# A change to a kernel

A Trainium2 kernel in raw Bass. Each change is traced through the code before it is run; then its result is given, and at the end why.

## The inputs

From the reference program:

~~~python
kernel_name = 'mk_vit_tower_cls_d1_tok_img768_r4_6041c1'
~~~

The reference program's inputs, by name, type and shape:

~~~text
x: float32 [32, 3, 112, 112]
cls_tok: float32 [1, 1, 192]
L0_tok_pl_w: float32 [192, 3, 16, 16]
L0_tok_pl_b: float32 [192]
L0_tok_pl_dw: float32 [192, 1, 3, 3]
L0_tok_pl_pw: float32 [192, 192, 1, 1]
L0_tok_pl_pwb: float32 [192]
L0_tok_pg_w1: float32 [192, 768, 1, 1]
L0_tok_pg_b1: float32 [192]
L0_tok_pg_dw: float32 [192, 1, 3, 3]
L0_tok_pg_pw: float32 [192, 192, 1, 1]
L0_tok_pg_pwb: float32 [192]
L0_tok_pg_w2: float32 [192, 192, 1, 1]
L0_tok_pg_b2: float32 [192]
L0_tok_alpha: float32 [1, 192, 1, 1]
L0_tok_f1_dw: float32 [192, 1, 3, 3]
L0_tok_f1_pw: float32 [192, 192, 1, 1]
L0_tok_f1_pwb: float32 [192]
L0_tok_f2_dw: float32 [192, 1, 3, 3]
L0_tok_f2_pw: float32 [192, 192, 1, 1]
L0_tok_f2_pwb: float32 [192]
L0_tok_f3_dw: float32 [192, 1, 3, 3]
L0_tok_f3_pw: float32 [192, 192, 1, 1]
L0_tok_f3_pwb: float32 [192]
L0_tok_ln_g: float32 [192]
L0_tok_ln_b: float32 [192]
L0_tok_cls: float32 [1, 1, 192]
L0_attn_w_qkv: float32 [192, 576]
L0_attn_w_out: float32 [192, 192]
L0_ffn_moe0_W1: float32 [192, 768]
L0_ffn_moe0_b1: float32 [768]
L0_ffn_moe0_W2: float32 [768, 192]
L0_ffn_moe0_b2: float32 [192]
L0_ffn_A1_W: float32 [5, 192, 768]
L0_ffn_A1_b: float32 [5, 768]
L0_ffn_A2_W: float32 [5, 768, 192]
L0_ffn_A2_b: float32 [5, 192]
L0_ffn_G_W: float32 [6, 192, 2]
L0_ffn_mids: int32 [64]
~~~

## The kernel

This version passes the check below. Parts that the changes do not touch are left out, as marked.

~~~python
from contextlib import ExitStack
import numpy as np
import concourse.bass as bass
from concourse import mybir
from concourse.alu_op_type import AluOpType as ALU
F32 = mybir.dt.float32
ACT = mybir.ActivationFunctionType
AXX = mybir.AxisListType.X
B, CIN, IMG, PATCH, D = 32, 3, 112, 16, 192
G = IMG // PATCH
NTOK = G * G
S = NTOK + 2
# ... lines 13 to 15 left out
DA, DB = 128, D - 128
NCH, CI = 4, 8
CT = NTOK * CI
NPAIR = NCH // 2
HD = D // 2
NH, DH = 12, 16
HP = NH // 2
NG, GI = 8, 4
NT = B // 2
ROWS = 64
NMAIN = S - 6
# ... lines 27 to 42 left out
LAYERS = ("loc", "g", "w2", "f1", "f2", "f3")
LW = 2 * D + 128
def vit_tower(nc, x, plw, w1k, had, pww, vec, bcw, cst, wqk, wout, mw1, mw2, a1, a2, gw, out_main, out_cls, h2x):
    ctx = ExitStack()
    with ctx:
        def sb(name, cols, parts=128):
            return ctx.enter_context(nc.sbuf_tensor(name, [parts, cols], F32))
        def sem(name):
            return ctx.enter_context(nc.semaphore(name))
        xreg = sb("xreg", NCH * KC * CT)
        wereg = sb("wereg", 2 * GI * HP * S)
        hadreg = sb("hadreg", CIN * 2 * D + 2 * PIX)
        gelreg = sb("gelreg", 2 * NCH * CT)
        dwreg = sb("dwreg", 2 * NCH * CT)
        mixreg = sb("mixreg", 2 * NCH * CT)
        locreg = sb("locreg", 12 * CT)
        g2reg = sb("g2reg", 6 * CT)
        cureg = sb("cureg", 6 * CT)
        tapreg = sb("tapreg", 6 * CT)
# ... lines 62 to 66 left out
        PW = sb("PW", len(LAYERS) * LW)
# ... lines 68 to 72 left out
        WE = wereg[:, 0:KC * 2 * D].rearrange("p (k n) -> p k n", k=KC)
# ... lines 74 to 76 left out
        DWA = dwreg[:, :].rearrange("p (b c n) -> p b c n", b=2, c=NCH)
        GM = mixreg[:, 0:NCH * CT].rearrange("p (c n) -> p c n", c=NCH)
        DWM = mixreg[:, NCH * CT:2 * NCH * CT].rearrange("p (c n) -> p c n", c=NCH)
        def six(reg, i=0):
            return reg[:, i * 6 * CT:(i + 1) * 6 * CT].rearrange("p (u n) -> p u n", u=6)
# ... lines 82 to 96 left out
        HE = [g2reg[:, i * HC * 2 * HD:(i + 1) * HC * 2 * HD].rearrange("p (c r n) -> p c r n", c=HC, r=2)
              for i in range(2)]
        low = locreg[:, 6 * CT:12 * CT]
        HIDT = low[:, 0:HC * GI * ROWS].rearrange("p (c i j) -> p c i j", c=HC, i=GI)
        KV = low[:, HC * GI * ROWS:HC * GI * ROWS + GI * 2 * HP * 17].rearrange("p (i h d) -> p i h d", i=GI, d=17)
# ... lines 102 to 128 left out
        PSUM = ctx.enter_context(nc.psum_tensor("PSUM", [128, 8, 512], F32))
# ... lines 130 to 133 left out
        acc_done = sem("acc_done")
        acc_read = sem("acc_read")
        centre = sem("centre")
        tap = sem("tap")
        fused = sem("fused")
        tanh_done, gate_step = sem("tanh_done"), sem("gate_step")
        d3_zero, d3_ready, t3_ready = sem("d3_zero"), sem("d3_ready"), sem("t3_ready")
# ... lines 141 to 155 left out
        pt_done, pt_lo, pt_hi, av_done, rden, o_ready = (
            sem("pt_done"), sem("pt_lo"), sem("pt_hi"), sem("av_done"), sem("rden"), sem("o_ready"))
        ot_done, ot_ready, proj_done, h2_ready, h2b_ready = (
            sem("ot_done"), sem("ot_ready"), sem("proj_done"), sem("h2_ready"), sem("h2b_ready"))
        t2_done, x2_ready, tok_ready = sem("t2_done"), sem("x2_ready"), sem("tok_ready")
        f1_done, gelu_done, f2_done, y_ready, y_free = (
            sem("f1_done"), sem("gelu_done"), sem("f2_done"), sem("y_ready"), sem("y_free"))
        h2x_stored, hc_loaded, gate_done, gate_max, gate_exp, gate_dve = (
            sem("h2x_stored"), sem("hc_loaded"), sem("gate_done"), sem("gate_max"), sem("gate_exp"), sem("gate_dve"))
# ... lines 165 to 172 stand in the diff
        for st in STEPS:
            first_unit[st] = _n
            _n += UNITS[st[0]]
        NUNITS = _n
        LAST = first_unit[STEPS[-1]]
        LAST_BANKS = (6, 7, 6, 7)
        DW = [("dw", 0), ("dw", 1), ("dw", 2), ("dw", 3), ("f1", 0), ("f1", 1), ("f2", 0), ("f2", 1), ("f3", 0), ("f3", 1)]
        dw_at = {b: i for i, b in enumerate(DW)}
        def on_pe(b):
            return ("p" + b[0][1:], b[1]) in STEPS
        def batch_units(b):
            kind, i = b
            if kind == "dw":
                return [(GA[:, 0, i, :], DWA[:, 0, i, :], "dw_loc"), (GA[:, 1, i, :], DWA[:, 1, i, :], "dw_g"),
                        (GM[:, i, :], DWM[:, i, :], "dw_mixed")]
            units = (2 * i, 2 * i + 1) if on_pe(b) else (2 * i, 2 * i + 1, 4 + i)
            return [(CUR[:, u, :], TAP[:, u, :], kind + ("_P" if u >= 4 else "_A")) for u in units]
        def centres_done(b):
            return sum(len(batch_units(c)) for c in DW[:dw_at[b] + 1])
        def taps_done(b):
            return 8 * centres_done(b)
# ... lines 194 to 199 left out
        nfused = {("w2", 0): 3, ("w2", 1): 6, ("f2", 0): 9, ("f2", 1): 12}
        def units_of_pair(i):
            return (2 * i, 2 * i + 1, 4 + i)
        def bank_of(n):
            return n % 8 if n < LAST else LAST_BANKS[n - LAST]
        def bank(n, cols, parts=slice(0, 128)):
            return PSUM[parts, bank_of(n), 0:cols]
        def times(g, k, c=0):
            return k * g + c
        def wait(eng, s, value):
            if not isinstance(value, int) or value > 0:
                eng.wait_ge(s, value)
        @block.sync
        def _(sp):
            sp.dma_start(HAD, had).then_inc(ld_had, 16)
            sp.dma_start(W1K, w1k).then_inc(ld_had, 16)
            sp.dma_start(WE[:, :, 0:DA], plw[:, :, 0:DA]).then_inc(ld_plw, 16)
            sp.dma_start(WE[:, :, 2 * DA:2 * DA + DB], plw[:, :, DA:D]).then_inc(ld_plw, 16)
# ... lines 218 to 230 left out
            sp.wait_ge(acc_done, first_unit[("p3", NPAIR - 1)] + 1)
# ... lines 232 to 251 left out
        def _(pe):
            def mm(out, lhsT, rhs, start, stop):
                return nc.tensor.matmul(out, lhsT, rhs, start=start, stop=stop)
            def free_bank(n):
                if 8 <= n < LAST:
                    pe.wait_ge(acc_read, n - 7)
                elif n >= LAST + 2:
                    pe.wait_ge(acc_read, n - 1)
            def haar_weights():
                pe.wait_ge(ld_had, 32)
                for j, (m, c0, nco) in enumerate(((0, 0, 2), (0, 2, 1), (1, 0, 2), (1, 2, 1))):
                    for h in range(2):
                        last = mm(bank(j, nco * D), HAD[:, h, m * 128:(m + 1) * 128],
                                  W1K[:, h, c0:c0 + nco, :], h == 0, h == 1)
                    last.then_inc(acc_done, 1)
            def embed(c):
                n = first_unit[("e", c)]
# ... lines 269 to 271 left out
                for j, w0 in enumerate((0, DA, 2 * DA)):
                    if c == 0 and j == 1:
                        pe.wait_ge(acc_read, 4)
                    free_bank(n + j)
                    for k in range(KC):
                        last = mm(bank(n + j, CT), WE[:, k, w0:w0 + 128], X[:, c, k, :], k == 0, k == KC - 1)
                    last.then_inc(acc_done, 1)
            def pointwise(layer, i):
                w = LAYERS.index(layer) * LW
                wa, wb, wd = PW[:, w:w + D], PW[:, w + D:w + 2 * D], PW[:, w + 2 * D:w + 2 * D + 128]
                n = first_unit[(layer, i)]
                if layer in ("loc", "g"):
                    pe.wait_ge(tap, taps_done(("dw", 2 * i + 1)))
                    b = ("loc", "g").index(layer)
                    half = slice(DB * b, DB * b + DB)
                    a_in = [DWA[:, b, 2 * i + j, :] for j in range(2)]
                    b_in = [(half, DWM[half, 2 * i + j, :]) for j in range(2)]
                else:
                    if layer == "w2":
                        pe.wait_ge(acc_read, first_unit[("g", i)] + 3)
# ... lines 292 to 319 stand in the diff
                free_bank(n)
                pe.wait_ge(dg_ready, layer)
                if layer == 2:
                    pe.wait_ge(acc_read, first_unit[("f1", i)] + 3)
                else:
                    pe.wait_ge(fused, nfused[("w2" if layer == 1 else "f2", i)])
                src, acc = CUR[:, 4 + i, :], bank(n, CT)
                mm(acc, DG[:, layer - 1, 4, :], src, True, False)
                for j, (dy, dx) in enumerate(SHIFTS):
                    last = mm(shifted(acc, dy, dx, False), DG[:, layer - 1, (dy + 1) * 3 + dx + 1, :],
                              shifted(src, dy, dx, True), False, j == len(SHIFTS) - 1)
                last.then_inc(acc_done, 1)
            def f3_tiles(i, q):
                w = LAYERS.index("f3") * LW
                wa, wb = PW[:, w:w + D], PW[:, w + D:w + 2 * D]
                n = first_unit[("f3", i)]
                free_bank(n + q)
                pe.wait_ge(d3_ready, 2 * i + q // 2 + 1)
                pe.wait_ge(acc_read, first_unit[("p3", i)] + 1)
                for u in range(2):
                    t = 8 * i + 2 * q + u
                    half = slice(DB * (q // 2), DB * (q // 2) + DB)
                    at = (8 * i + 2 * (t % 4)) * ROWS
                    out = PSUM[:, bank_of(n + q), u * D:(u + 1) * D]
                    mm(out, D3A[:, 2 * t * ROWS:(2 * t + 2) * ROWS], wa, True, False)
                    last = mm(out, D3P[half, at:at + 2 * ROWS], wb[half, :], False, True)
                last.then_inc(acc_done, 1)
            def step(kind, i):
                if kind == "w":
                    haar_weights()
                elif kind == "e":
                    embed(i)
                elif kind == "f3":
                    for q in range(4):
                        f3_tiles(i, q)
# ... lines 355 to 361 stand in the diff
                step(*st)
            def halves(n, cols):
                return PSUM[0:HD, n, 0:2 * cols].rearrange("p (k n) -> p k n", k=2)
            def transpose_in(src, n):
                out = halves(n, 2 * 128)
                for u in range(2):
                    for k in range(2):
                        last = nc.tensor.transpose(out[:, k, u * 128:(u + 1) * 128],
                                                   src[:, u * D + k * HD:u * D + (k + 1) * HD], IDN)
# ... lines 371 to 379 left out
            def q_or_k(g, which):
# ... lines 381 to 384 left out
                for m in range(2):
                    for k in range(2):
                        last = mm(out[:, m, :], WQK[:, (k * 4 + which * 2 + m) * HD:(k * 4 + which * 2 + m + 1) * HD],
                                  XT[:, k * GI * S:(k + 1) * GI * S], k == 0, k == 1)
                last.then_inc((q_done, k_done)[which], 1)
            def kt(g):
# ... lines 391 to 393 left out
                for n in range(2):
                    for i in range(2):
                        for k in range(2):
                            last = nc.tensor.transpose(PSUM[:, 4 + n, i * D + k * HD:i * D + (k + 1) * HD],
                                                       KT2[:, k * GI + 2 * n + i, :, :], IDN[0:HD, 0:HD])
                    last.then_inc(kt_done, 1)
            def scores(g, u):
# ... lines 401 to 403 left out
                for k in range(2):
                    for e in range(2):
                        last = mm(PSUM[ROWS * e:ROWS * e + ROWS, 2 + k, 0:HP * S], QT[:, k, 2 * u + e, :],
                                  BD[:, k, 2 * u + e, :, :], True, True)
                last.then_inc(s_done, 1)
            def transpose_probs(g, u):
# ... lines 410 to 415 left out
                for a in range(HP):
                    last = nc.tensor.transpose(PSUM[:, 4 + a // 3, (a % 3) * 128:(a % 3 + 1) * 128],
                                               P[:, u, 2 * a:2 * a + 2, :], IDN)
                last.then_inc(pt_done, 1)
            def attend(g, u, ahead):
                wait(pe, pt_lo, times(g, 2, u + 1))
                wait(pe, pt_hi, times(g, 2, u + 1))
                if u == 0 and ahead:
                    wait(pe, q_ready, times(g, 1, 2))
                elif u == 0:
# ... lines 426 to 428 left out
                for a in range(HP):
                    for e in range(2):
                        last = mm(PSUM[ROWS * e:ROWS * e + ROWS, 0, a * 34:(a + 1) * 34],
                                  PT[:, a, ROWS * e:ROWS * e + ROWS], KV[:, 2 * u + e, 2 * a:2 * a + 2, :], True, True)
                last.then_inc(av_done, 1)
            def transpose_out(g, u, ahead):
                wait(pe, o_ready, times(g, 2, u + 1))
                if u == 0 and ahead:
                    wait(pe, k_ready, times(g, 1, 2))
                n = 1 - u
                for k in range(2):
                    last = nc.tensor.transpose(PSUM[0:HD, n, k * 128:(k + 1) * 128], OTOK[:, k * HD:(k + 1) * HD], IDN)
                last.then_inc(ot_done, 1)
            def project(g, u):
# ... lines 443 to 445 left out
                for k in range(2):
                    last = mm(PSUM[:, 1, 0:D], OT[:, k * 128:(k + 1) * 128], WOUT[:, k * D:(k + 1) * D], k == 0, k == 1)
                last.then_inc(proj_done, 1)
            def ffn_up(g, j):
# ... lines 450 to 452 left out
                elif j == 1:
# ... lines 454 to 457 left out
                for c in (2 * j, 2 * j + 1):
                    for k in range(2):
                        last = mm(PSUM[:, 6 + j % 2, (c % 2) * GI * NMAIN:(c % 2 + 1) * GI * NMAIN],
# ... lines 461 to 463 left out
            def ffn_down(g, u):
                if u == 0:
                    wait(pe, gelu_done, times(g, 3, 3))
                for c in range(HC):
                    last = mm(PSUM[:, 7, u * D:(u + 1) * D], HIDT[:, c, 2 * u:2 * u + 2, :],
                              MW2[:, c * D:(c + 1) * D], c == 0, c == HC - 1)
                if u == 1:
                    last.then_inc(f2_done, 1)
            def body(g, ahead, ffn, down):
                scores(g, 0)
                if ahead:
# ... lines 475 to 480 stand in the diff
                    f3_tiles(NPAIR - 1, 0)
                scores(g, 1)
# ... lines 483 to 488 stand in the diff
                    f3_tiles(NPAIR - 1, 1)
                transpose_probs(g, 0)
                if ahead:
                    q_or_k(g + 1, 1)
                attend(g, 0, ahead)
                transpose_probs(g, 1)
                if ffn:
                    ffn_up(g - 1, 2)
                else:
                    f3_tiles(NPAIR - 1, 2)
                transpose_out(g, 0, ahead)
                attend(g, 1, ahead)
                if ahead:
                    kt(g + 1)
                project(g, 0)
# ... lines 504 to 511 stand in the diff
            pe.wait_ge(ld_moe, 32)
            pe.wait_ge(acc_read, LAST)
            t1(0)
            q_or_k(0, 0)
            q_or_k(0, 1)
# ... lines 517 to 523 stand in the diff
            body(NG - 1, False, True, True)
            ffn_down(NG - 2, 1)
            t2(NG - 1)
            ffn_up(NG - 1, 0)
            ffn_up(NG - 1, 1)
            ffn_up(NG - 1, 2)
            pe.wait_ge(tok_ready, NG)
            pe.wait_ge(ld_gw, 16)
            gwv = GW[:, :].rearrange("p (k r a n) -> p k r a n", k=2, r=2, a=3)
            for r in range(2):
                for a in range(3):
                    for k in range(2):
                        last = mm(PSUM[B * a:B * a + B, 0, 2 * r:2 * r + 2], TOKv[:, k, r, a, :], gwv[:, k, r, a, :],
# ... lines 537 to 540 left out
            def second_layer(r):
# ... lines 542 to 545 left out
                for c in range(HC):
                    last = mm(PSUM[0:96, 0, r * D:(r + 1) * D], HE[0][:, c, r, :], a2v[:, c, 3 + r, :], c == 0, c == HC - 1)
                if r == 1:
                    last.then_inc(e2_done, 1)
            for n, (a, c0, c1) in enumerate(((0, 0, 6), (1, 0, 6), (2, 0, 6), (3, 0, 3), (3, 3, 6), (4, 0, 3), (4, 3, 6))):
# ... lines 551 to 554 left out
                for c in range(c0, c1):
                    for k in range(2):
                        rhs = TOKv[:, k, :, a, :] if a < 3 else TOKv[:, k, a - 3, :, :]
                        last = mm(PSUM[:, nb, (c - c0) * w:(c - c0 + 1) * w],
# ... lines 559 to 562 left out
                elif n in (4, 6):
                    second_layer(n // 2 - 2)
            pe.wait_ge(e1_read, 7)
            for r in range(2):
                for c in range(HC):
                    for a in range(3):
                        last = mm(PSUM[B * a:B * a + B, 3 + r, 0:D], HE[1][:, c, r, B * a:B * a + B],
                                  a2v[:, c, a, :], c == 0, c == HC - 1)
                last.then_inc(e2_done, 1)
        @block.scalar
# ... lines 573 to 580 stand in the diff
                    read(j)
                    src = bank(j, nco * D).rearrange("p (c o) -> p c o", o=D)
                    dst = WE[:, 2 * c0 + m:2 * (c0 + nco - 1) + m + 1:2, :]
                    nc.scalar.activation(dst[:, :, DA:2 * DA], src[:, :, 0:DA], ACT.Copy)
                    nc.scalar.activation(dst[:, :, 2 * DA + DB:], src[:, :, DA:D], ACT.Copy).then_inc(acc_read, 1)
            def embed_evict(c):
                n = first_unit[("e", c)]
                for j, (dst, bias) in enumerate(((GA[:, 0, c, :], "bias_loc"), (GA[:, 1, c, :], "bias_g"),
# ... lines 589 to 596 stand in the diff
                    part = "_P" if j == 2 else "_A"
                    p = (j == 2)
                    read(n + j)
                    src = bank(n + j, CT)
                    if layer == "loc":
                        nc.scalar.activation(LOC[:, u, :], src, ACT.Identity, bias=v("plb" + part))
                        if i == 0 and j == 0:
                            act.wait_ge(gate_step, 8)
                        nc.scalar.activation(LM[:, u, :], src, ACT.Identity, bias=TH[:, 8 + p:9 + p],
                                             scale=TH[:, 4 + p:5 + p]).then_inc(acc_read, 1)
                    elif layer == "g":
                        nc.scalar.activation(G2[:, u, :], src, ACT.Gelu, bias=v("pgb" + part)).then_inc(acc_read, 1)
                    elif layer == "w2":
                        nc.scalar.activation(CUR[:, u, :], src, ACT.Copy, scale=TH[:, 2 + p:3 + p]).then_inc(acc_read, 1)
                    else:
                        nc.scalar.activation(CUR[:, u, :], src, ACT.Relu, bias=v(layer + "b" + part)).then_inc(acc_read, 1)
            def by_image(src, dst):
                s = src.rearrange("p (t i) -> p i t", i=CI)
                d = dst.rearrange("p (i r) -> p i r", r=ROWS)
                nc.scalar.activation(d[:, :, 0:NMAIN], s[:, :, 4:NTOK], ACT.Copy)
                return nc.scalar.activation(d[:, :, NMAIN:NTOK], s[:, :, 0:4], ACT.Copy)
            def d3(i):
                act.wait_ge(tap, taps_done(("f3", i)))
# ... lines 620 to 623 left out
            def depthwise_evict(layer, i):
                n = first_unit[("p%d" % layer, i)]
                read(n)
                if layer == 3:
                    act.wait_ge(d3_zero, 1)
                    by_image(bank(n, CT), D3P[:, i * CI * ROWS:(i + 1) * CI * ROWS]).then_inc(acc_read, 1)
                else:
                    nc.scalar.activation(TAP[:, 4 + i, :], bank(n, CT), ACT.Copy).then_inc(acc_read, 1)
            def f3_evict(i, q):
                n = first_unit[("f3", i)] + q
                read(n)
                nc.scalar.activation(T3[:, (4 * i + q) * 2 * D:(4 * i + q + 1) * 2 * D], bank(n, 2 * D),
                                     ACT.Copy).then_inc(acc_read, 1)
            act.wait_ge(ld_vec, 16)
            a0 = VEC["alpha_A"][0]
            nc.scalar.activation(TH[:, 0:2], V[:, a0:a0 + 2], ACT.Tanh).then_inc(tanh_done, 1)
            act.wait_ge(ld_plw, 32)
            haar_evict()
# ... lines 642 to 666 stand in the diff
                f3_evict(0, q)
            depthwise_evict(3, 1)
            def halves(n, cols):
                return PSUM[0:HD, n, 0:2 * cols].rearrange("p (k n) -> p k n", k=2)
            def xt(g):
                wait(act, t1_done, times(g, 1, 1))
                src = PSUM[0:HD, 1, :].rearrange("p (m j) -> p m j", j=ROWS)
                wait(act, k_done, times(g, 1))
                nc.scalar.activation(XT[:, :].rearrange("p (m j) -> p m j", j=S), src[:, :, 0:S], ACT.Copy).then_inc(xt_ready, 1)
            def x2t(g):
# ... lines 677 to 679 left out
                nc.scalar.activation(X2T[:, :], PSUM[0:HD, 0, :], ACT.Copy).then_inc(x2_ready, 1)
            def qt(g):
                wait(act, q_done, times(g, 1, 1))
                wait(act, s_done, times(g, 2))
                nc.scalar.activation(QT[:, :, :, 0:S].rearrange("p k i j -> p (k i) j"),
                                     PSUM[0:HD, 0, 0:2 * GI * S].rearrange("p (m j) -> p m j", j=S), ACT.Copy).then_inc(q_ready, 1)
            def kt2(g):
# ... lines 687 to 689 left out
                src = PSUM[0:HD, 1, 0:2 * GI * S].rearrange("p (m o j) -> p m o j", o=1, j=S)
                nc.scalar.activation(KT2[:, :, :, 0:S], src.to_broadcast([HD, 2 * GI, 2, S]), ACT.Copy).then_inc(k_ready, 1)
            def kv(g):
                for n in range(2):
                    wait(act, kt_done, times(g, 2, n + 1))
                    wait(act, av_done, times(g, 2))
                    for r in range(2):
                        half = slice(ROWS * r, ROWS * r + ROWS)
                        for i in range(2):
                            src = PSUM[half, 4 + n, i * D:(i + 1) * D].rearrange("p (a d) -> p a d", d=2 * DH)
                            dst = KV[half, 2 * n + i, r:NH:2, 0:DH]
                            last = nc.scalar.activation(dst, src[:, :, r * DH:(r + 1) * DH], ACT.Copy)
# ... lines 702 to 705 left out
            def probs_lo(g, u):
                wait(act, pt_done, times(g, 2, u + 1))
                wait(act, av_done, times(g, 2, u))
                nc.scalar.activation(PT[:, 0:3, :].rearrange("p a i -> p (a i)"), PSUM[:, 4, 0:384], ACT.Copy).then_inc(pt_lo, 1)
            def ot(g, u):
                wait(act, ot_done, times(g, 2, u + 1))
                wait(act, proj_done, times(g, 2, u))
                nc.scalar.activation(OT[:, :], PSUM[0:HD, 1 - u, 0:256], ACT.Copy).then_inc(ot_ready, 1)
            def gelus(g, j):
                wait(act, f1_done, times(g, 3, j + 1))
                wait(act, f2_done, times(g, 1))
                for c in (2 * j, 2 * j + 1):
                    src = PSUM[:, 6 + j % 2, (c % 2) * GI * NMAIN:(c % 2 + 1) * GI * NMAIN].rearrange("p (i j) -> p i j", j=NMAIN)
                    last = nc.scalar.activation(HIDT[:, c, :, 0:NMAIN], src, ACT.Gelu, bias=v("moe_b1", c))
# ... lines 720 to 729 stand in the diff
                    f3_evict(NPAIR - 1, 0)
                if ahead:
                    qt(g + 1)
                exps(g, 1)
                load_table(ACT.Gelu)
                if not ffn:
                    f3_evict(NPAIR - 1, 1)
                probs_lo(g, 0)
                if ffn:
                    gelus(g - 1, 0)
                if ahead:
                    kt2(g + 1)
                if ffn:
                    gelus(g - 1, 1)
                probs_lo(g, 1)
                if ffn:
                    gelus(g - 1, 2)
                else:
                    f3_evict(NPAIR - 1, 2)
                ot(g, 0)
                if ahead:
# ... lines 751 to 758 stand in the diff
            kt2(0)
# ... lines 760 to 766 stand in the diff
            x2t(NG - 1)
            for j in range(3):
                gelus(NG - 1, j)
            for n, (a, c0, c1) in enumerate(((0, 0, 6), (1, 0, 6), (2, 0, 6), (3, 0, 3), (3, 3, 6), (4, 0, 3), (4, 3, 6))):
                act.wait_ge(e1_done, n + 1)
                nb = 1 + n if n < 5 else n - 4
                w = 64 if a < 3 else 96
                for c in range(c0, c1):
                    src = PSUM[:, nb, (c - c0) * w:(c - c0 + 1) * w]
                    if a < 3:
                        src = src.rearrange("p (r n) -> p r n", r=2)
                        dst = HE[0][:, c, :, B * a:B * a + B]
                    else:
                        dst = HE[1][:, c, a - 3, :]
                    last = nc.scalar.activation(dst, src, ACT.Gelu, bias=v("exp_b1", a * HC + c))
# ... lines 782 to 787 left out
        def _(dve):
# ... lines 789 to 798 left out
            step(nc.vector.tensor_scalar(TH[:, 4:6], TH[:, 2:4], -1.0, 1.0, ALU.mult, ALU.add))
            step(nc.vector.tensor_tensor(TH[:, 6:8], TH[:, 2:4], V[:, q0:q0 + 2], ALU.mult))
            step(nc.vector.tensor_tensor(TH[:, 8:10], TH[:, 4:6], V[:, p0:p0 + 2], ALU.mult))
            step(nc.vector.tensor_tensor(TH[:, 8:10], TH[:, 8:10], TH[:, 6:8], ALU.add))
            nc.vector.memset(NIL[:, 0:1], 0.0)
            step(nc.vector.memset(NEG[:, :], -0.5))
            step(nc.vector.tensor_copy(TH[:, 0:2], TH[:, 2:4]))
            step(nc.vector.tensor_copy(TH[:, 6:8], TH[:, 4:6]))
# ... lines 807 to 818 stand in the diff
                                                       scalar=v(f, (dy + 1) * 3 + dx + 1), in1=acc,
                                                       op0=ALU.mult, op1=ALU.add).then_inc(tap, 1)
            def fuse(layer, i, other):
                n = first_unit[(layer, i)]
                for j, u in enumerate(units_of_pair(i)):
                    dve.wait_ge(acc_read, n + j + 1)
                    nc.vector.tensor_tensor(CUR[:, u, :], CUR[:, u, :], other[:, u, :], ALU.add).then_inc(fused, 1)
            for c in range(NCH):
                taps(("dw", c))
            for i in range(NPAIR):
                fuse("w2", i, LM)
                taps(("f1", i))
            for i in range(NPAIR):
                taps(("f2", i))
            fuse("f2", 0, LOC)
            taps(("f3", 0))
            fuse("f2", 1, LOC)
            def wait_bn(s, value):
                wait(dve, s, value)
                if not isinstance(value, int):
                    dve.sem_inc(passed, 1)
            def statistics(i, src, u):
                nc.vector.bn_stats(ST[:, (2 * i + u) * 6:(2 * i + u + 1) * 6], src).then_inc(stats[i], 1)
# ... lines 842 to 881 left out
            def tokens_d(g):
                wait(dve, rstd[1], times(g, 1, 1))
                wait(dve, t1_done, times(g, 1))
                for u in range(2):
                    nc.vector.tensor_scalar(XN[:, u * D:(u + 1) * D], H[:, bass.ds(times(g, 2 * D, u * D), D)], mean(1, u),
                                            RS[:, 2 + u:3 + u], ALU.subtract, ALU.mult).then_inc(xn_ready, 1)
            def tokens(g):
# ... lines 889 to 891 left out
                tokens_d(g)
# ... lines 893 to 901 left out
            def minus_max(g, u):
                wait(dve, s_done, times(g, 2, u + 1))
                s = PSUM[:, 2:4, 0:HP * S].rearrange("p k (h j) -> p k h j", j=S)
# ... lines 905 to 912 left out
            def probs_hi(g, u):
                wait(dve, pt_done, times(g, 2, u + 1))
                wait(dve, av_done, times(g, 2, u))
                nc.vector.tensor_copy(PT[:, 3:6, :].rearrange("p a i -> p (a i)"), PSUM[:, 5, 0:384]).then_inc(pt_hi, 1)
            def normalise(g, u):
                wait(dve, av_done, times(g, 2, u + 1))
                av = PSUM[:, 0, 0:NH * 17].rearrange("p (h d) -> p h d", d=17)
# ... lines 920 to 924 left out
            def residual(g, u):
                wait(dve, proj_done, times(g, 2, u + 1))
                at = bass.ds(times(g, 2 * D, u * D), D)
                nc.vector.tensor_tensor(H2[:, at], PSUM[:, 1, 0:D], H[:, at], ALU.add).then_inc(h2_ready, 1)
# ... lines 929 to 940 left out
            def ffn_out(g):
# ... lines 942 to 944 left out
                nc.vector.tensor_tensor(Y, PSUM[:, 7, 0:2 * D], H2B[:, bass.ds(times(g, 2 * D), 2 * D)], ALU.add).then_inc(y_ready, 1)
            def body(g, two_ahead, ahead, out):
                minus_max(g, 0)
                if two_ahead:
                    tokens_a(g + 2)
                minus_max(g, 1)
                if out:
                    ffn_out(g - 2)
                if two_ahead:
                    tokens_b(g + 2)
                probs_hi(g, 0)
                if two_ahead:
                    tokens_c(g + 2)
                normalise(g, 0)
                probs_hi(g, 1)
                if ahead:
                    block_diagonal(g + 1, 0)
                normalise(g, 1)
                if ahead:
                    block_diagonal(g + 1, 1)
                if two_ahead:
                    tokens_d(g + 2)
                residual(g, 0)
                residual(g, 1)
                norm2(g, 0)
# ... lines 970 to 982 stand in the diff
            block_diagonal(0, 0)
            block_diagonal(0, 1)
            tokens_d(1)
            body(0, True, True, False)
            body(1, True, True, False)
            dve.wait_ge(acc_read, NUNITS)
            with dve.Fori(2, NG - 2) as g:
                body(g, True, True, True)
            body(NG - 2, False, True, True)
            body(NG - 1, False, False, True)
            ffn_out(NG - 2)
            dve.wait_ge(gate_done, 1)
            lg = PSUM[0:96, 0, 0:4].rearrange("p (r n) -> p r n", r=2)
# ... lines 996 to 1020 left out
            for r in range(2):
                cols = slice(r * D, (r + 1) * D)
                nc.vector.tensor_tensor(EU[:, cols], PSUM[0:96, 0, cols], (EB3, EB4)[r][0:96, :], ALU.add).then_inc(e_mix, 1)
# ... lines 1024 to 1029 left out
            for r in range(2):
# ... lines 1031 to 1033 left out
                nc.vector.tensor_tensor(EU[:, second], PSUM[0:96, 3 + r, 0:D], EBK[0:96, :], ALU.add).then_inc(e_mix, 1)
                dve.wait_ge(e_mix, 5 + 2 * r)
                nc.vector.scalar_tensor_tensor(out=ER[:, second], in0=EU[:, second], scalar=GT[:, 37 + 2 * r:38 + 2 * r],
                                               in1=ER[:, cols], op0=ALU.mult, op1=ALU.add).then_inc(e_mix, 1)
        @block.gpsimd
        def _(gp):
            gp.wait_ge(acc_done, first_unit[("e", NCH - 1)] + 3)
            gp.wait_ge(ld_vec, 16)
            gp.wait_ge(ld_cst, 16)
            for k, f in enumerate(("f1_P", "f2_P", "f3_P")):
# ... lines 1044 to 1050 stand in the diff
            gp.memset(QT[:, :, :, S:ROWS], 0.0)
            gp.memset(KT2[:, :, :, S:ROWS], 0.0)
            gp.memset(P[:, :, :, S:ROWS], 0.0)
            gp.memset(HIDT[:, :, :, NMAIN:ROWS], 0.0)
            gp.memset(KV, 0.0).then_inc(consts, 1)
            gp.wait_ge(consts, 1)
            for r in range(2):
                gp.memset(KV[ROWS * r:ROWS * r + ROWS, :, r:NH:2, DH:DH + 1], 1.0).then_inc(pads_zero, 1)
                gp.wait_ge(pads_zero, r + 1)
            def power(i, at, n):
                return gp.tensor_tensor(RS[:, at:at + n], VE[:, 2 * i + at % 2:2 * i + at % 2 + n],
                                        NEG[:, :].to_broadcast([128, n]), ALU.pow)
            def norms(g):
                wait(gp, var_eps[0], times(g, 1, 1))
                power(0, 0, 2).then_inc(rstd[0], 1)
                wait(gp, rstd[0], times(g, 1, 1))
                gp.tensor_tensor(RS[:, 6:8], RS[:, 0:2], PMASK.to_broadcast([128, 2]), ALU.mult).then_inc(rstd_masked, 1)
                wait(gp, var_eps[1], times(g, 1, 1))
                power(1, 2, 2).then_inc(rstd[1], 1)
            def norm2(g):
                for u in range(2):
                    wait(gp, var_eps[2], times(g, 2, u + 1))
                    gp.tensor_tensor(RS[:, 4 + u:5 + u], VE[:, 4 + u:5 + u], NEG[:, :], ALU.pow).then_inc(rstd[2], 1)
                at = bass.ds(times(g, 2 * D), 2 * D)
                gp.tensor_tensor(H2B[:, at].rearrange("p (u c) -> p u c", u=2), H2[:, at].rearrange("p (u c) -> p u c", u=2),
                                 MB2.rearrange("p (o c) -> p o c", o=1).to_broadcast([128, 2, D]), ALU.add).then_inc(h2b_ready, 1)
            def class_tokens(g):
                wait(gp, x2_ready, times(g, 1, 1))
                x2 = X2T[:, :].rearrange("p (k u e j) -> p k u e j", k=2, u=2, e=2)
                for k in range(2):
                    for r in range(2):
                        for e in range(2):
                            dst = TOKv[:, k, r, :, bass.ds(times(g, 2, 16 * e), 2)]
                            gp.tensor_copy(dst[:, 1:3, :], x2[:, k, :, e, NMAIN + r:NMAIN + 4:2].rearrange("p u a -> p a u"))
                            last = gp.tensor_copy(dst[:, 0, :], x2[:, k, :, e, NTOK + r])
                last.then_inc(tok_ready, 1)
            gp.wait_ge(ld_cst, 16)
            gp.wait_ge(ld_bc, 16)
            gp.wait_ge(gate_step, 6)
            norms(0)
            norms(1)
            def body(g, ffn, two_ahead):
                if ffn:
                    class_tokens(g - 1)
                if two_ahead:
                    norms(g + 2)
                norm2(g)
            body(0, False, True)
            with gp.Fori(1, NG - 2) as g:
                body(g, True, True)
            body(NG - 2, True, False)
            body(NG - 1, True, False)
# ... lines 1103 to 1114 left out
def kernel(**inputs):
# ... lines 1116 to 1125 left out
    x = x.reshape(KC, 128, NCH, CT).transpose(1, 2, 0, 3)
# ... lines 1127 to 1130 left out
    for name in ("pl_pw", "pg_pw", "pg_w2", "f1_pw", "f2_pw", "f3_pw"):
        w = t[name].reshape(D, D).T
        bd = z((128, 128), f32)
        bd[:DB, :DB] = w[DA:, DA:]
        bd[DB:, DB:] = w[DA:, DA:]
        blocks += [w[:DA], np.concatenate([w[DA:], w[DA:]]), bd]
    pww = np.concatenate(blocks, 1)
    def part_a(w):
        return w.reshape(D, -1)[:DA]
    def part_p(w):
        return np.concatenate([w.reshape(D, -1)[DA:]] * 2)
    def mixed(p, q):
        return np.concatenate([p.reshape(D, -1)[DA:], q.reshape(D, -1)[DA:]])
# ... lines 1144 to 1181 left out
    args = [nc.dram_tensor(k, w.shape, mybir.dt.from_np(w.dtype), kind="ExternalInput").ap() for k, w in arrays.items()]
    args.append(nc.dram_tensor("out_main", (128, NT * D), F32, kind="ExternalOutput").ap())
    args.append(nc.dram_tensor("out_cls", (96, 2 * D), F32, kind="ExternalOutput").ap())
    args.append(nc.dram_tensor("h2x", (NCLS, 2, NT, D), F32, kind="Internal").ap())
# ... lines 1186 to 1190 left out
~~~

## The check

Each version is built for the chip and then run in the instruction-level simulator with its race detector on. The run must end, and the outputs must be finite and agree with the reference within bounds. A version can fail by a data race, a semaphore race, a deadlock, NaN or inf, wrong values, a read of memory that it has not written, or a refusal by the build. The simulator fills memory that was never written with NaN and refuses most reads of bytes that still belong to an earlier tile.

## Change 1, to the kernel above

~~~diff
--- before.py
+++ after.py
@@ -165,8 +165,8 @@
         e1_done, e1_read, e2_done, e_mix, cls_stored = (
             sem("e1_done"), sem("e1_read"), sem("e2_done"), sem("e_mix"), sem("cls_stored"))
         block = ctx.enter_context(nc.Block())
-        STEPS = [("w", 0), ("e", 0), ("e", 1), ("e", 2), ("e", 3), ("loc", 0), ("g", 0), ("w2", 0),
-                 ("loc", 1), ("g", 1), ("w2", 1), ("f1", 0), ("p1", 1), ("f1", 1), ("p2", 0), ("f2", 0),
+        STEPS = [("w", 0), ("e", 0), ("e", 1), ("e", 2), ("e", 3), ("g", 0), ("loc", 0), ("w2", 0),
+                 ("g", 1), ("loc", 1), ("w2", 1), ("f1", 0), ("p1", 1), ("f1", 1), ("p2", 0), ("f2", 0),
                  ("p2", 1), ("f2", 1), ("p3", 0), ("f3", 0), ("p3", 1), ("f3", 1)]
         UNITS = {"w": 4, "e": 3, "loc": 3, "g": 3, "w2": 3, "f1": 3, "f2": 3, "f3": 4, "p1": 1, "p2": 1, "p3": 1}
         first_unit, _n = {}, 0
@@ -292,28 +292,27 @@
                         src = G2
                     else:
                         pe.wait_ge(tap, taps_done((layer, i)))
-                        if on_pe((layer, i)):
-                            pe.wait_ge(acc_read, first_unit[("p" + layer[1], i)] + 1)
                         src = TAP
                     a_in = [src[:, 2 * i + j, :] for j in range(2)]
                     b_in = [(slice(DB * j, DB * j + DB), src[DB * j:DB * j + DB, 4 + i, :]) for j in range(2)]
+                outs = [PSUM[DB * j:DB * j + DB, bank_of(n + 2), 0:CT] for j in range(2)]
                 for j in range(2):
                     free_bank(n + j)
+                    mm(bank(n + j, CT), wa[:, 0:DA], a_in[j], True, False)
+                free_bank(n + 2)
+                for j in range(2):
+                    mm(outs[j], wa[:, DA:D], a_in[j], True, False)
+                if layer[0] == "f" and on_pe((layer, i)):
+                    pe.wait_ge(acc_read, first_unit[("p" + layer[1], i)] + 1)
+                for j in range(2):
                     half, rhs = b_in[j]
-                    mm(bank(n + j, CT), wa[:, 0:DA], a_in[j], True, False)
                     mm(bank(n + j, CT), wb[half, 0:DA], rhs, False, True).then_inc(acc_done, 1)
-                free_bank(n + 2)
-                outs = [PSUM[DB * j:DB * j + DB, bank_of(n + 2), 0:CT] for j in range(2)]
                 if layer in ("loc", "g"):
-                    for j in range(2):
-                        mm(outs[j], wa[:, DA:D], a_in[j], True, False)
                     for j in range(2):
                         half, rhs = b_in[j]
                         last = mm(outs[j], wb[half, DA:D], rhs, False, True)
                 else:
-                    mm(bank(n + 2, CT), wd, src[:, 4 + i, :], True, False)
-                    for j in range(2):
-                        last = mm(outs[j], wa[:, DA:D], a_in[j], False, True)
+                    last = mm(bank(n + 2, CT), wd, src[:, 4 + i, :], False, True)
                 last.then_inc(acc_done, 1)
             def depthwise(layer, i):
                 n = first_unit[("p%d" % layer, i)]
@@ -355,7 +354,7 @@
                 elif kind[0] == "p":
                     depthwise(int(kind[1]), i)
                 else:
-                    if (kind, i) == ("loc", 0):
+                    if (kind, i) == ("g", 0):
                         pe.wait_ge(ld_pw, 16)
                     pointwise(kind, i)
             for st in STEPS[:-1]:
@@ -475,6 +474,8 @@
                     t1(g + 1)
                 if down:
                     ffn_down(g - 2, 1)
+                elif ffn:
+                    f3_tiles(NPAIR - 1, 3)
                 if ffn:
                     t2(g - 1)
                 else:
@@ -483,6 +484,8 @@
                 if ahead:
                     q_or_k(g + 1, 0)
                 if ffn:
+                    if not down:
+                        pe.wait_ge(acc_read, NUNITS)
                     ffn_up(g - 1, 0)
                     ffn_up(g - 1, 1)
                 else:
@@ -504,8 +507,6 @@
                 transpose_out(g, 1, ahead)
                 if ffn:
                     ffn_down(g - 1, 0)
-                else:
-                    f3_tiles(NPAIR - 1, 3)
                 project(g, 1)
             pe.wait_ge(ld_cst, 16)
             pe.wait_ge(ld_attn, 32)
@@ -517,7 +518,6 @@
             kt(0)
             pe.wait_ge(pads_zero, 2)
             body(0, True, False, False)
-            pe.wait_ge(acc_read, NUNITS)
             body(1, True, True, False)
             with pe.Fori(2, NG - 1) as g:
                 body(g, True, True, True)
@@ -573,8 +573,11 @@
         def _(act):
             def read(n, done=1):
                 act.wait_ge(acc_done, n + 1)
-            def centre_taps(b):
-                for src, dst, f in batch_units(b):
+            def centre_taps(b, ready=None, value=0):
+                units = batch_units(b)
+                for j, (src, dst, f) in enumerate(units):
+                    if ready is not None:
+                        act.wait_ge(ready, value + j + 1)
                     nc.scalar.activation(dst, src, ACT.Copy, scale=v(f, 4)).then_inc(centre, 1)
             def haar_evict():
                 for j, (m, c0, nco) in enumerate(((0, 0, 2), (0, 2, 1), (1, 0, 2), (1, 2, 1))):
@@ -589,8 +592,7 @@
                                                  (GM[:, c, :], "bias_mixed"))):
                     read(n + j)
                     nc.scalar.activation(dst, bank(n + j, CT), ACT.Gelu, bias=v(bias)).then_inc(acc_read, 1)
-                act.wait_ge(acc_read, n + 3)
-                centre_taps(("dw", c))
+                centre_taps(("dw", c), acc_read, n)
             def pointwise_evict(layer, i):
                 n = first_unit[(layer, i)]
                 for j, u in enumerate(units_of_pair(i)):
@@ -642,25 +644,21 @@
             for c in range(NCH):
                 embed_evict(c)
             for i in range(NPAIR):
+                pointwise_evict("g", i)
                 pointwise_evict("loc", i)
-                pointwise_evict("g", i)
                 pointwise_evict("w2", i)
-                act.wait_ge(fused, nfused[("w2", i)])
-                centre_taps(("f1", i))
+                centre_taps(("f1", i), fused, nfused[("w2", i)] - 3)
             for i in range(NPAIR):
                 if on_pe(("f1", i)):
                     depthwise_evict(1, i)
                 pointwise_evict("f1", i)
-                act.wait_ge(acc_read, first_unit[("f1", i)] + 3)
-                centre_taps(("f2", i))
+                centre_taps(("f2", i), acc_read, first_unit[("f1", i)])
             depthwise_evict(2, 0)
             pointwise_evict("f2", 0)
+            centre_taps(("f3", 0), fused, nfused[("f2", 0)] - 3)
             depthwise_evict(2, 1)
-            act.wait_ge(fused, nfused[("f2", 0)])
-            centre_taps(("f3", 0))
             pointwise_evict("f2", 1)
-            act.wait_ge(fused, nfused[("f2", 1)])
-            centre_taps(("f3", 1))
+            centre_taps(("f3", 1), fused, nfused[("f2", 1)] - 3)
             depthwise_evict(3, 0)
             d3(0)
             for q in range(4):
@@ -720,10 +718,12 @@
                 last.then_inc(gelu_done, 1)
             def load_table(function):
                 nc.scalar.activation(NIL[:, 1:2], NIL[:, 0:1], function)
-            def body(g, ahead, ffn):
+            def body(g, ahead, ffn, down=True):
                 if ahead:
                     xt(g + 1)
                 exps(g, 0)
+                if ffn and not down:
+                    f3_evict(NPAIR - 1, 3)
                 if ffn:
                     x2t(g - 1)
                 else:
@@ -751,8 +751,6 @@
                     load_table(ACT.Exp)
                     kv(g + 1)
                 ot(g, 1)
-                if not ffn:
-                    f3_evict(NPAIR - 1, 3)
             act.wait_ge(pads_zero, 2)
             xt(0)
             qt(0)
@@ -760,7 +758,7 @@
             d3(1)
             kv(0)
             body(0, True, False)
-            body(1, True, True)
+            body(1, True, True, False)
             with act.Fori(2, NG - 1) as g:
                 body(g, True, True)
             body(NG - 1, False, True)
@@ -807,12 +805,12 @@
             def taps(b, j0=0, j1=len(SHIFTS)):
                 units = batch_units(b)
                 before = taps_done(b) - 8 * len(units)
-                if j0 == 0:
-                    dve.wait_ge(centre, centres_done(b))
                 for j in range(j0, j1):
                     dy, dx = SHIFTS[j]
                     for i, (src, dst, f) in enumerate(units):
-                        if j:
+                        if j == 0:
+                            dve.wait_ge(centre, centres_done(b) - len(units) + i + 1)
+                        else:
                             dve.wait_ge(tap, before + len(units) * (j - 1) + i + 1)
                         acc = shifted(dst, dy, dx, False)
                         nc.vector.scalar_tensor_tensor(out=acc, in0=shifted(src, dy, dx, True),
@@ -970,13 +968,17 @@
                 norm2(g, 1)
             dve.wait_ge(ld_bc, 16)
             dve.wait_ge(ld_cst, 16)
-            taps(("f3", 1))
-            dve.wait_ge(acc_read, first_unit[("f3", 0)] + 2)
+            taps(("f3", 1), 0, 3)
+            dve.wait_ge(acc_read, first_unit[("f3", 0)] + 1)
             tokens_a(0)
+            taps(("f3", 1), 3, 4)
             tokens_b(0)
             tokens_c(0)
+            taps(("f3", 1), 4, 5)
+            tokens_d(0)
+            taps(("f3", 1), 5, 8)
+            dve.wait_ge(acc_read, first_unit[("f3", 0)] + 4)
             tokens_a(1)
-            tokens_d(0)
             tokens_b(1)
             tokens_c(1)
             dve.wait_ge(pads_zero, 2)
@@ -1044,7 +1046,7 @@
                 w = V[:, VEC[f][0]:VEC[f][0] + 9].rearrange("p (t o) -> p t o", o=1).to_broadcast([128, 9, 128])
                 gp.tensor_tensor(DG[:, k, :, :], IDN.rearrange("p (o n) -> p o n", o=1).to_broadcast([128, 9, 128]), w,
                                  ALU.mult).then_inc(dg_ready, 1)
-            gp.wait_ge(acc_done, first_unit[("g", 1)] + 3)
+            gp.wait_ge(acc_done, first_unit[("loc", 1)] + 3)
             gp.memset(mixreg[:, 0:(B + B // 2) * ROWS], 0.0).then_inc(d3_zero, 1)
             gp.wait_ge(acc_done, first_unit[("w2", 1)] + 3)
             gp.wait_ge(fused, 6)
~~~

### Trace

1. The hunks, in order.
 - STEPS: `g` before `loc` in each pair, so `first_unit` of both move; acc_done/acc_read numbering changes.
 - PE `pointwise`: all start matmuls (banks n, n+1, two halves of n+2) first, the `acc_read` wait for the PE depthwise later, `wd` becomes the stop.
 - `ld_pw` wait moves to `("g", 0)`.
 - PE `body`: `f3_tiles(NPAIR - 1, 3)` (bank 7) goes from body 0's end into body 1; the NUNITS wait goes before `ffn_up(g - 1, 0)`.
 - ACT `centre_taps`: per-unit waits on acc_read or fused; eviction order `g`, `loc`; `centre_taps(("f3", 0))` moves up.
 - ACT `body`: `f3_evict(NPAIR - 1, 3)` moves into body 1.
 - DVE `taps`: per-unit centre waits; the `f3,1` taps are interleaved with tokens; new acc_read waits.
 - GpSimd: the mixreg memset waits for `("loc", 1)`.

2. Numbering. w takes 0–3, e 4–15, g0 16–18, loc0 19–21, w2,0 22–24, g1 25–27, loc1 28–30, w2,1 31–33, f1,0 34–36, p1,1 37, f1,1 38–40, p2,0 41, f2,0 42–44, p2,1 45, f2,1 46–48, p3,0 49, f3,0 50–53, p3,1 54, f3,1 55–58. LAST = 55, NUNITS = 59. ACT evicts g, loc, w2 per pair, then f1,0; p1,1; f1,1; p2,0; f2,0; p2,1; f2,1; p3,0; f3,0; p3,1. That equals the PE order, so the counts on acc_done and acc_read name the right units.

3. Does `g` before `loc` leave an operand unready? `b = ("loc", "g").index(layer)` keeps the DWA plane and the DWM half. Both layers wait `taps_done(("dw", 2 * i + 1))`. w2 waits `first_unit[("g", i)] + 3` = 19 for G2, which is right. LM is needed in `fuse("w2", i, LM)`, which waits for w2's acc_read, and ACT's in-order reads put loc before that. The TH scales used by w2,0 come after loc0's `gate_step` wait of 8. The g eviction needs only V. `ld_pw` is taken at the first pointwise step. The mixreg memset writes columns 0–3071, over GM and DWM; the last PE reader of DWM is now loc,1, and the new wait (31) covers it. The waits of the sync queue between the left-out lines cannot be checked for a `("g", 1)` bound.

4. Matmul groups. Can `outs[1]` with start clear the bits of `outs[0]`? `outs[0]` writes partitions 0–63, `outs[1]` 64–127. The Trainium skill's PSUM page says that `first_mm` clears the bank only on the quadrants written, so quadrants 0–1 and 2–3 stay independent. `wd` then adds over 128 partitions with all bits set at the same CT = 392 columns. For loc and g each half is finished with `wb`. Banks n, n+1, n+2 are distinct modulo 8, so interleaving them loses no sum. The sums are the same as before.

5. Does taking all three `free_bank` waits before the first acc_done block? The largest waits acc_read ≥ n − 5, units up to n − 6. For f1,1 (n = 38) that is 33, inside w2,1's units. ACT reads those without needing unit 38. No cycle.

6. The moved depthwise wait: `layer[0] == "f" and on_pe((layer, i))`. For w2, `on_pe` would look at `("p2", i)`, which is in STEPS, and a wait on it would hang; the test on "f" excludes it. For f1,0 there is no p1,0, and the DVE taps produce TAP[4]. For f1,1, f2,0 and f2,1 the wait precedes every use of `src[..., 4 + i, :]`: the `wb` matmuls and `wd`. The start matmuls read only TAP 2i and 2i+1, covered by the tap wait.

7. Per-unit centre waits. dw: `n + j + 1` matches the eviction order GA0, GA1, GM. f1,0: fused 1, 2, 3 for units 0, 1, 4. f1,1: `nfused - 3` = 3, so 4 and 5 for units 2 and 3. f2: acc_read of f1's first two units. f3,0: fused 7, 8; f3,1: fused 10, 11. The DVE increments fused in the order 2i, 2i+1, 4+i. Each wait has one in-order producer.

8. ACT no longer waits for fused 6, 9 or 12. Does a later ACT write overtake the third fuse? CUR[5] is rewritten by f1,1's eviction after acc_done; PE passed p1,1, which waits `nfused` = 6, earlier. p3,0 waits 9 and p3,1 waits 12. Between centre f3,1 and p3,1's eviction, ACT writes D3P, d3's target and T3. The third fuse reads LOC[5] and CUR[5]. T3 needs 8 × 384 = 3072 columns and neither CUR (2352) nor the LOC half can hold it; its definition is left out. Nothing printed overlaps.

9. Centre writes TAP 0 and 1 for f3,0 before `depthwise_evict(2, 1)`. The PE reads of f2,0 are finished, since ACT has waited for all three of its units. Its fused 7, 8 need `fuse("f2", 0, LOC)`, preceded on DVE by the f2,1 taps, whose centres ACT has already issued. PE's p2,1 waits for nothing on that path. No cycle.

10. DVE taps: `centres_done(b) - len(units) + i + 1`. f1,0: centres_done is 15, so 13, 14, 15. ACT issues unit i's centre after its source is fused or evicted, so source and destination are both ordered, including DVE's own fuse writes. Split calls (0–3, 3–4, 4–5, 5–8) run j = 0..7 once each; every j > 0 still waits `before + len(units) * (j - 1) + i + 1`.

11. Tokens between taps. `tokens_a(0)` waits 51: unit 50 holds T3 columns 0–383, and H group 0 is columns 0–383 too, so one unit per group fits. `tokens_a(1)` waits 54, all of f3,0. ACT reaches those evictions after d3(0), which needs the f3,0 taps, so the wait comes true. The new order a, b, c, d, then the next a is the loop body's order across trips. `tokens_d(0)` waits `rstd[1]` from `norms(0)`, which depends on var_eps from the hidden parts a–c.
 Could a token buffer overlay TAP or CUR, still live? TAP is also read by ACT's d3(1) after `kt2(0)`, late in the original as well, so an overlay there would be unsafe already. An overlay on CUR cannot be excluded: those definitions are left out.

12. The late tile q = 3. Body 1 alone has ffn true and down false, so PE and ACT each run it once. `f3_tiles` waits acc_read ≥ 57: unit 56 out of bank 7, read in body 0. PE order in body 1: scores, t1(2), tile 3, t2(0). ACT order: xt(2), exps, `f3_evict(1, 3)`, x2t(0). These agree. PE's NUNITS wait before `ffn_up(0, 0)` protects banks 6 and 7 and needs only that eviction. DVE's NUNITS wait follows its body 1, and T3 group 7 is first needed at g = 5. D3A columns 1792–2047 and D3P 768–1023 must live longer; no printed write reaches them, and GpSimd's memset is earlier.

13. Weighing. No printed line shows a race, a cycle or a changed sum. The riskiest access is tile 3 in bank 7 in body 1, closed by `free_bank(n + q)` before it and `pe.wait_ge(acc_read, NUNITS)` after it. The residual doubt is storage reuse in left-out lines, mainly the token buffers written before the f3,1 taps end. The forecast is a pass.

Verdict before the run: it passes the check (chance of passing: 81 in 100).

### Result

The version passed the check.

## Why change 1 passed

A near version failed with a data race:

~~~text
RaceCondition: Single-core race (core 0)
WRITE(mixreg) without proper synchronization with prior op READ(mixreg) which is PE instruction #118, but this WRITE is only synchronized with PE instructions through #111.
Prior Instruction I-258 :  PE Matmult out=[dt.float32@PSUM_set+3072:[[4096, 64], [1, 392]]] in=[dt.float32@mixreg_set+2352:[[3136, 64], [1, 392]], dt.float32@PW_set+320:[[3072, 64], [1, 64]]] start_tensor_calc=False stop_tensor_calc=True tile_size=(64, 64) tile_position=(0, 0) 
Current Instruction I-2679 :  PL Memset wait:S[acc_done]>=28 out=[dt.float32@mixreg_set:[[3136, 128], [1, 3072]]] mode=Const constant=0  update:S[d3_zero]++1
~~~

From that version to this one:

~~~diff
--- before.py
+++ after.py
@@ -1047,5 +1047,5 @@
                 gp.tensor_tensor(DG[:, k, :, :], IDN.rearrange("p (o n) -> p o n", o=1).to_broadcast([128, 9, 128]), w,
                                  ALU.mult).then_inc(dg_ready, 1)
-            gp.wait_ge(acc_done, first_unit[("g", 1)] + 3)
+            gp.wait_ge(acc_done, first_unit[("loc", 1)] + 3)
             gp.memset(mixreg[:, 0:(B + B // 2) * ROWS], 0.0).then_inc(d3_zero, 1)
             gp.wait_ge(acc_done, first_unit[("w2", 1)] + 3)
~~~

The place most easily broken is a wait far from the reordering. Change 1 swaps `g` and `loc` in `STEPS`, so for pair 1 `g` takes units 25–27 and `loc` takes 28–30. GpSimd then clears `mixreg[:, 0:(B + B // 2) * ROWS]`, columns 0–3071, which covers GM and the first 1504 columns of DWM. PE reads DWM as `b_in` in both `loc` and `g`, so the clear must follow whichever comes last. The line `gp.wait_ge(acc_done, first_unit[("loc", 1)] + 3)` waits for 31, the last `loc` matmul's increment.

The near version kept `("g", 1)`, which now gives 25 + 3 = 28. Its message shows `wait:S[acc_done]>=28` on the memset, against a PE matmul reading `mixreg_set+2352`, which is `DWM[:, 2, :]`, with weights at `PW_set+320`. That is column 320 = D + DA of the first layer, `loc`: the half-0 `wb` matmul of unit 30, past the 28th increment. In the kernel before the change, `g` came last, so `("g", 1)` + 3 was 31 and protected the same read.

The rule, from the code and the message: a wait on a running count covers only the instructions up to that increment.

The trace in hindsight. The forecast was right. Step 3 decided it: it names the memset, the columns 0–3071, the last DWM reader and the count 31, the very order whose absence the near version shows.

Step 5 holds: for f1,1 (n = 38) the largest `free_bank` wait is `acc_read` ≥ `n - 5` = 33, which needs units up to 32, and w2,1 has units 31–33, so there is no cycle in these waits.

Steps 8 and 11 rested on left-out definitions (T3, token buffers). The pass settles those overlaps for the simulator only; a chip run is not run. Step 3's left-out sync-queue waits are likewise settled there.

To carry over. When units counted by one running semaphore are reordered, recompute every wait that names a unit as "the last reader", above all on another engine that overwrites the buffer.
